# A change to a kernel

A Trainium2 kernel in raw Bass. Each change is traced through the code before it is run; then its result is given, and at the end why.

## The inputs

From the reference program:

~~~python
kernel_name = 'mk_flamingo_gated_d2_seqx_r4_8d3de0'
~~~

The reference program's inputs, by name, type and shape:

~~~text
x: float32 [16, 256, 256]
ctx_1024: float32 [16, 256, 256]
g_xattn: float32 [2]
g_ffn: float32 [2]
L0_xattn_Wq: float32 [256, 256]
L0_xattn_Wk: float32 [256, 256]
L0_xattn_Wv: float32 [256, 256]
L0_ffn_gate_w: float32 [32, 256]
L0_ffn_e_bias: float32 [32]
L0_ffn_up_w: float32 [32, 128, 256]
L0_ffn_down_w: float32 [32, 256, 128]
L0_ffn_shared_up_w: float32 [512, 256]
L0_ffn_shared_down_w: float32 [256, 512]
L1_xattn_wq: float32 [256, 256]
L1_xattn_bq: float32 [256]
L1_xattn_wk: float32 [256, 256]
L1_xattn_bk: float32 [256]
L1_xattn_wv: float32 [256, 256]
L1_xattn_bv: float32 [256]
L1_xattn_wo: float32 [256, 256]
L1_xattn_bo: float32 [256]
L1_ffn_W_fc: float32 [1024, 256]
L1_ffn_W_proj: float32 [256, 1024]
~~~

## The kernel

This version passes the check below. Parts that the changes do not touch are left out, as marked.

~~~python
from contextlib import ExitStack
import numpy as np
import concourse.bass as bass
from concourse import mybir
F32 = mybir.dt.float32
F16 = mybir.dt.float16
I32 = mybir.dt.int32
ALU = mybir.AluOpType
ACT = mybir.ActivationFunctionType
AX_X = mybir.AxisListType.X
P = 128
NB, SEQ, D = 16, 256, 256
# ... lines 13 to 15 left out
TT = T // P
# ... lines 17 to 20 left out
TOP_GROUPS, TOP_K = 4, 6
# ... lines 22 to 88 left out
        eng.wait_ge(self.reader(step), self.read_at(g, step))
class Ring:
    def __init__(self, banks, full, read, order):
        self.banks, self.full, self.read = banks, full, read
        self.place = {step: i for i, step in enumerate(order)}
    def bank(self, step):
        return self.banks[self.place[step] % len(self.banks)]
    def reader(self, step):
        return self.read[self.place[step] % len(self.banks)]
    def wait_free(self, eng, step):
        wait(eng, self.reader(step), self.place[step] // len(self.banks))
    def wait_full(self, eng, step):
        eng.wait_ge(self.full, self.place[step] + 1)
    def wait_read(self, eng, step):
        eng.wait_ge(self.reader(step), self.place[step] // len(self.banks) + 1)
class Events:
    def __init__(self, sem, each=1):
        self.sem, self.each = sem, each
    def at(self, n, k=0):
        return n * self.each + k + 1
def by_slot(steps):
    assert len({at for at, _ in steps}) == len(steps)
    return [step for _, step in sorted(steps)]
def spike_thresholds():
    one = np.float32
    def spikes(drive):
        mem, n = one(0), 0
        for _ in range(STEPS):
            reset = one(mem - one(THRESHOLD) > 0)
            mem = one(BETA) * mem + drive - reset * one(THRESHOLD)
            n += int(mem - one(THRESHOLD) > 0)
        return n
    found = []
    for n in range(1, STEPS + 1):
        none, some = 0, int(np.float32(2 * STEPS * THRESHOLD).view(np.int32))
        while some - none > 1:
            half = (none + some) // 2
            if spikes(np.int32(half).view(np.float32)) >= n:
                some = half
            else:
                none = half
        found.append(float(np.int32(some).view(np.float32)))
    return found
def constants():
    c = np.zeros((P, CCOLS), np.float32)
    def put(name, a):
        o, n = CONSTS[name]
        c[:a.shape[0], o:o + n] = a.reshape(a.shape[0], n)
    half = D // 2
    scale_vec = (np.arange(0, D, 2, dtype=np.float32) + np.float32(0.4 * D)) / np.float32(1.4 * D)
    pos = np.arange(SEQ, dtype=np.float32)
    scale = scale_vec[None, :] ** (pos / np.float32(512.0))[:, None]
    freqs = np.float32(1.0) / np.float32(10000.0) ** (np.arange(half, dtype=np.float32) / np.float32(half))
    angle = pos[:, None] * freqs[None, :]
    undo = np.float32(SR)
    put("cq", (np.cos(angle) * scale * undo).T)
    put("sq", (np.sin(angle) * scale * undo).T)
    put("ck", (np.cos(angle) * (1.0 / scale) * undo).T)
    put("sk", (np.sin(angle) * (1.0 / scale) * undo).T)
    gap = np.concatenate([np.arange(SEQ), np.arange(P)])[None, :] - np.arange(P)[:, None]
    put("decay", np.where(gap >= 0, np.float32(0.96875) ** gap.astype(np.float32), 0) / (SR * SR))
    put("ident", np.eye(P))
    den = np.zeros((P, P))
    den[32 * (np.arange(P) // 32) + HD, np.arange(P)] = 1
    put("den", den)
    put("tri", np.arange(P)[:, None] < np.arange(P)[None, :])
    put("room", np.tile(np.arange(EXPERTS) * ROOM + TILE, (P, 1)))
    put("expert", np.tile(np.arange(EXPERTS), (P, 1)))
    put("full", np.tile(np.arange(NB * SEQ // TILE) * TILE, (P, 1)))
    numbers = np.arange(PASSES)[None, :] * P + np.arange(P)[:, None]
    put("tile", numbers[:, :, None] * np.array([1, TILE])[None, None, :])
    return c
def build(nc, x, ctx, gates, weights0, weights_r, weights1, consts, ebias, bqk, bv, x_mid, ct_mid, xs, ys, den_mid, out):
    with ExitStack() as whole:
        sem = lambda name: whole.enter_context(nc.semaphore(name))
        psum = [whole.enter_context(nc.psum_tensor(f"bank{b}", [P, 512], F32)) for b in range(8)]
        def sb(name, shape, dt=F32, to=whole):
            return to.enter_context(nc.sbuf_tensor(name, shape, dt))
        w1_hi, w1_lo = (sb(f"w1_{n}", [P, WCOLS[1]], F16) for n in ("hi", "lo"))
        table = sb("table", [P, CCOLS])
# ... lines 169 to 174 stand in the diff
        bias_e = sb("bias_e", [P, EXPERTS])
        bias_qk = sb("bias_qk", [P, 4])
        bias_v = sb("bias_v", [P, D])
        def const(name):
            o, n = CONSTS[name]
            return table[:, o:o + n]
        ident = const("ident")
        layer0 = whole.enter_context(ExitStack())
        w0 = sb("w0", [P, WCOLS[0]], to=layer0)
        w_hi, w_lo = (None, w1_hi), (None, w1_lo)
        w_routed = sb("w_routed", [P, (EXPERTS + 1) * 2 * RCOLS], F16, layer0)
        cnt = sb("cnt", [P, EXPERTS], to=layer0)
        over = sb("over", [P, EXPERTS, T * GROUPS // TILE], to=layer0)
        tiles = [sb(f"tiles{n}", [P, 16 + EXPERTS], to=layer0) for n in range(2)]
        begun = sb("begun", [P, PASSES, EXPERTS], to=layer0)
        whose = sb("whose", [P, PASSES], to=layer0)
        start_row = sb("start_row", [P, PASSES, EXPERTS], to=layer0)
        mine = sb("mine", [P, PASSES, EXPERTS], to=layer0)
        tab = sb("tab", [P, PASSES, 3], to=layer0)
        tab_row = sb("tab_row", [1, 3, PASSES * P], I32, layer0)
        bases = sb("bases", [P, EXPERTS], to=layer0)
        zeros = sb("zeros", [P, TILE * ROW_COLS // P], to=layer0)
        mask = sb("mask", [P, GROUPS * TT, EXPERTS], F16, layer0)
        before = sb("before", [P, GROUPS + 1, EXPERTS], F16, layer0)
        rank1 = sb("rank1", [P, GROUPS * TT, EXPERTS], to=layer0)
        def weight(part, name, start, n):
            layer, at, _ = WEIGHTS[name]
            return part[layer][:, at + start:at + start + n]
        loaded = [sem(f"weights_loaded{i}") for i in range(STAGES)]
        consts_in = sem("consts_in")
        tanh_done = sem("tanh_done")
        setup_done = sem("setup_done")
        sent = [sem(f"rows_sent{r}") for r in range(3)]
        stored = [sem(f"y_stored{b}") for b in range(4)]
        y_row_in = sem("y_row_in")
        tab_bank, tab_banks = psum[7], psum[6:8]
        counted, tabled, tab_full, tab_in = (sem(f"t_{n}") for n in ("counted", "tabled", "tab_full", "tab_in"))
        tallied = sem("tallied")
        with ExitStack() as first:
            block = first.enter_context(nc.Block())
            n = STAGE[0]
            @block.sync
            def _(sp):
                for t, src in ((table[:, :], consts), (bias_qk[:, :], bqk),
                               (bias_e[:, :], ebias.partition_broadcast(P)),
                               (bias_v[:, :], bv.partition_broadcast(P)),
                               (gate_in[:, :], gates.partition_broadcast(P))):
                    sp.dma_start(t, src).then_inc(consts_in, 16)
                for s in range(STAGES):
                    sp.dma_start(w0[:, s * n:(s + 1) * n], weights0[:, s * n:(s + 1) * n]).then_inc(loaded[s], 16)
            @block.scalar
            def _(act):
                act.wait_ge(consts_in, 5 * 16)
                nc.scalar.activation(tanh_g[:, :], gate_in[:, :], ACT.Tanh).then_inc(tanh_done, 1)
            @block.vector
            def _(dve):
                nc.vector.memset(minus_half[:, :], -0.5).then_inc(setup_done, 1)
                dve.wait_ge(consts_in, 5 * 16)
                nc.vector.memset(ones16[:, :], 1.0)
                nc.vector.memset(zeros[:, :], 0.0)
                nc.vector.tensor_copy(tri16[:, :], const("tri"))
                nc.vector.tensor_copy(ident16[:, :], ident).then_inc(setup_done, 1)
                dve.wait_ge(tanh_done, 1)
                for k, undo in enumerate((1.0, 1 / SW, 1 / SW, 1 / STEPS)):
                    nc.vector.tensor_scalar(step_of[:, k:k + 1], tanh_g[:, k:k + 1], undo, None, ALU.mult) \
                      .then_inc(setup_done, 1)
        def parts3(a_hi, a_lo, b_hi, b_lo):
            return ((a_hi, b_hi), (a_hi, b_lo), (a_lo, b_hi))
        def product(pe, dst, pairs):
            todo = [ab for a_hi, a_lo, b_hi, b_lo in pairs for ab in parts3(a_hi, a_lo, b_hi, b_lo)]
            for n, (a, b) in enumerate(todo):
                mm = pe.matmul(dst, a, b, start=n == 0, stop=n == len(todo) - 1)
            return mm
        def run(main, *sides):
            never = 1000
            slots = [next(side, never) for side in sides]
            def until(now):
                for n, side in enumerate(sides):
                    while slots[n] <= now:
                        slots[n] = next(side, never)
# ... lines 255 to 266 left out
        with ExitStack() as first:
# ... lines 268 to 306 left out
            slot_row = [sb(f"slot_row{p}", [P, TT, TOP_K], I32, first) for p in range(2)]
# ... lines 308 to 340 left out
            SENT = 16 * TT * TOP_K
# ... lines 342 to 588 left out
            def steps_dve(dve, g):
# ... lines 590 to 690 left out
                def find_slots():
# ... lines 692 to 703 left out
                    V.tensor_scalar(slot_row[p][:, :, :], slot8[:, :, 0:TOP_K], -1.0, None, ALU.add) \
# ... lines 705 to 783 left out
            def steps_pool(pool, g):
                p = g % 2
                def power(k):
                    pool.wait_ge(var_done[k].sem, var_done[k].at(g, 0))
                    pool.wait_ge(normed[k].sem, normed[k].at(g, 0) - 1)
                    nc.gpsimd.tensor_tensor(rstd[k][:, :], var_eps[k][:, :], minus_half[:, :], ALU.pow) \
# ... lines 790 to 806 left out
                return ([(2, power, 0), (K_AT + 7, turn_k), (NORM_AT + 2, power, 1)]
                        + [(SEND_AT + 5 * (tt * TOP_K + k) // 4, send, tt, k) for tt in range(TT) for k in range(TOP_K)])
# ... lines 809 to 816 left out
        with ExitStack() as second:
            y_slot = sb("y_slot", [P, GROUPS * TT, EXPERTS], to=second)
            y_top = sb("y_top", [P, GROUPS * TT, 8], to=second)
            y_at, y_in_step = (sb(n, [P, GROUPS * TT, TOP_K], I32, second) for n in ("y_at", "y_in_step"))
# ... lines 821 to 965 left out
            def _(dve):
                n1 = STAGE[1]
                def y_rows(step):
# ... lines 969 to 978 left out
                    elif step == 5:
                        dve.drain()
                        V.tensor_scalar(y_at[:, :, :], y_top[:, :, 0:TOP_K], -1.0, None, ALU.add)
# ... lines 982 to 1044 left out
        with ExitStack() as second:
# ... lines 1046 to 1126 left out
            y_first = [prob[:, 2 * k:2 * k + 2, :, :].rearrange("p h k q -> p (h k q)") for k in range(TOP_K - 2)] \
# ... lines 1128 to 1454 left out
            def steps_dve(dve, g):
# ... lines 1456 to 1464 left out
                def add_first(b, k):
                    if (b, k) == (0, 0):
                        dve.wait_ge(x_in[0], 16)
                    if k % 4 == 0:
                        dve.wait_ge(y_got[b][k // 4], 2 * min(4, TOP_K - k) * 16)
# ... lines 1470 to 1472 left out
                def add_next(k):
                    if k == 0:
                        dve.wait_ge(x_in[1], 16)
                    if k % 4 == 0:
                        dve.wait_ge(y_next_got[k // 4], TT * min(4, TOP_K - k) * 16)
# ... lines 1478 to 1500 left out
                def moments_x():
                    if g == 1:
                        dve.drain()
                    else:
                        for s in y_added[g % 2]:
                            dve.wait_ge(s, 32 * TOP_K * (g // 2))
# ... lines 1507 to 1564 left out
                def add_attention(n):
                    tail.wait_full(dve, (n, "wo"))
                    V.scalar_tensor_tensor(out=x_of(n), in0=tail.bank((n, "wo"))[:, :].rearrange("p (q d) -> p q d", q=2),
                                           scalar=step_of[:, 2:3], in1=x_of(n), op0=ALU.mult, op1=ALU.add) \
                     .then_inc(tail.reader((n, "wo")), 1)
                def moments_of_f(n):
                    tail.wait_read(dve, (n, "wo"))
                    wait(dve, normed_f.sem, normed_f.at(n) - 1)
                    moments_of(x_of(n), PAIR, moments_f, var_eps_f, var_f)
                def normalise_f(n):
                    dve.wait_ge(rsqrt_f.sem, rsqrt_f.at(n))
                    if n > 0:
                        tail.wait_full(dve, (n - 1, "f"))
                    for k in range(PAIR):
                        ins = V.tensor_scalar(xn_f[:, k, :], x_of(n)[:, k, :], moments_f[:, k, 0:1], rstd_f[:, k:k + 1],
                                              ALU.subtract, ALU.mult)
                    ins.then_inc(normed_f.sem, 1)
                def low_f(n):
                    dve.wait_ge(f_high.sem, f_high.at(n))
                    V.scalar_tensor_tensor(out=xf_lo[:, :, :].rearrange("p d q -> p (d q)"), in0=tail.bank((n, "f"))[:, :],
                                           scalar=SX, in1=xf_hi[:, :, :].rearrange("p d q -> p (d q)"),
                                           op0=ALU.mult, op1=ALU.subtract).then_inc(tail.reader((n, "f")), 1)
                def low_hid(n, i):
                    dve.wait_ge(hid_high.sem, hid_high.at(n, i))
                    V.tensor_tensor(hid_lo[:, i % 2, :], hid[:, i % 2, :], hid_hi[:, i % 2, :], ALU.subtract) \
                     .then_inc(hid_low.sem, 1)
                def count(n):
                    dve.wait_ge(down_done.sem, down_done.at(n, UPS - 1))
                    V.tensor_scalar(spikes[:, :], acc[:, :], LEAST_DRIVE[0] * (SW * SF), None, ALU.is_ge)
                    for least in LEAST_DRIVE[1:]:
                        dve.drain()
                        ins = V.scalar_tensor_tensor(out=spikes[:, :], in0=acc[:, :], scalar=least * (SW * SF),
                                                     in1=spikes[:, :], op0=ALU.is_ge, op1=ALU.add)
                    ins.then_inc(counted.sem, 1)
                def add_spikes(n):
                    dve.wait_ge(counted.sem, counted.at(n))
                    V.scalar_tensor_tensor(out=x_of(n), in0=spikes[:, :].rearrange("p (q d) -> p q d", q=2),
                                           scalar=step_of[:, 3:4], in1=x_of(n), op0=ALU.mult, op1=ALU.add) \
                     .then_inc(fired.sem, 1)
                places = FRONT if g else FRONT0
                steps = ([(places[f"k{m}"] + 2, low_qk, m, 0) for m in range(2)]
                         + [(places[f"v{n}"] + 1, add_bias_v, n) for n in range(2)])
                if g == 0:
                    xs0, qs0, xs1, qs1 = (FRONT0[s] for s in ("xs0", "qs0", "xs1", "qs1"))
                    steps += [(xs0 - 3 + .1 * k, add_first, 0, k) for k in range(TOP_K)]
                    steps += [(xs0 - 2, moments_first, 0), (xs0 - 1, normalise_first, 0), (xs0 + 1, low_first, 0)]
                    steps += [(xs0 + 1.2 + .1 * k, add_first, 1, k) for k in range(4)]
                    steps += [(qs0 + 1, low_q_first, 0)]
                    steps += [(xs1 - 4 + .1 * k, add_first, 1, k) for k in range(4, TOP_K)]
                    steps += [(xs1 - 3, moments_first, 1), (xs1 - 1, normalise_first, 1), (xs1 + 1, low_first, 1),
                              (qs1 + 1.5, low_q_first, 1)]
                else:
                    if g == 1:
                        steps += [((9, 9.5, 11, 11.5, 13, 13.2)[k], add_next, k) for k in range(TOP_K)]
                    steps += ([(norm_at(g), moments_x), (norm_at(g) + 4, normalise)]
                              + [(FRONT[f"x{dt}"] + 1, low_x, dt) for dt in range(DT)]
                              + [(FRONT[f"q{m}"] + 1.5, low_qk, m, 2) for m in range(2)])
                for n, late in sequences(g):
                    steps += ([(MAX_AT + 2 * j + 1 + late, row_maxima, n, j) for j in pairs]
                              + [(TURN_AT + 2 + late, low_max, n), (MIXED + 3 + late, invert, n), (DIVIDE + late, divide, n),
                                 (DIVIDE + 2 + late, low_att, n), (WO_AT + 1 + late, add_attention, n),
                                 (WO_AT + 1 + late, moments_of_f, n), (WO_AT + 3.5 + late, normalise_f, n),
                                 (F_AT + 1.5 + late, low_f, n)]
                              + [(UP_AT + 2 * i + 3 + late, low_hid, n, i) for i in range(UPS)]
                              + [(COUNT_AT + late, count, n), (FIRED_AT + late, add_spikes, n)])
                return steps
            @block.vector
            def _(dve):
                for t in k_stack:
                    ins = V.memset(t[:, :, :], SM)
                ins.then_inc(preset, 1)
                for t in v_one:
                    ins = V.memset(t[:, :, :, HD:], 1.0)
                ins.then_inc(preset, 1)
                turns(dve, steps_dve)
            def add_routed(pool, g, k, tt):
                if k == 0:
                    pool.wait_ge(x_in[g % NXT], 16 * (g // NXT + 1))
                else:
                    pool.wait_ge(y_added[g % 2][tt // 2], 32 * (TOP_K * ((g - 2) // 2) + k))
# ... lines 1645 to 1659 stand in the diff
                    nc.gpsimd.tensor_tensor(rstd[:, tts], var_eps[:, tts], minus_half[:, 0:PAIR], ALU.pow).then_inc(rsqrt.sem, 1)
                def power_x():
                    pool.wait_ge(var_done.sem, var_done.at(norms(g)))
                    nc.gpsimd.tensor_tensor(rstd[:, :], var_eps[:, :], minus_half[:, :], ALU.pow).then_inc(rsqrt.sem, 1)
                def power_f(n):
                    pool.wait_ge(var_f.sem, var_f.at(n))
                    nc.gpsimd.tensor_tensor(rstd_f[:, :], var_eps_f[:, :], minus_half[:, 0:PAIR], ALU.pow) \
                      .then_inc(rsqrt_f.sem, 1)
                if g == 0:
                    first = [(gather_first, k, 2 * b + tt) for b in range(PAIR) for k in range(TOP_K) for tt in range(2)]
                    then = [(gather_next, k, tt) for k in range(TOP_K) for tt in range(TT)]
                    order = first[:17] + [(power_first, 0)] + first[17:] + then[:4] + [(power_first, 1)] + then[4:]
                    steps = [(.25 * i, *step) for i, step in enumerate(order)]
                else:
                    steps = [(norm_at(g) + 1, power_x)]
                if 0 < g < GROUPS - 1:
                    steps += [(norm_at(g) - 2 + 3 * k + .75 * tt, add_routed, pool, g + 1, k, tt)
                              for k in range(TOP_K) for tt in range(TT)]
                for n, late in sequences(g):
                    steps += [(WO_AT + 2 + late, power_f, n)]
                return steps
            @block.gpsimd
            def _(pool):
                for s in stored:
                    pool.wait_ge(s, 16 * (TILES // 4) // len(stored))
                pool.wait_ge(y_row_in, 1)
                turns(pool, steps_pool)
def kernel(**inputs):
    import concourse.bacc as _bacc
    from concourse.bass_utils import run_bass_kernel_spmd as _run
    a = {k: np.asarray(v) for k, v in inputs.items()}
    def tokens(v):
        return np.ascontiguousarray(v.reshape(GROUPS, TT, P, D).transpose(0, 2, 1, 3))
    def rows(w, cols=None):
        w = w if cols is None else w[:, cols]
        return w.reshape(DT, P, -1).transpose(1, 0, 2).reshape(P, -1)
    def up(w):
        return w.reshape(-1, P, DT, P).transpose(3, 0, 2, 1).reshape(P, -1)
    def down(w):
        return w.reshape(D, -1, P).transpose(2, 1, 0).reshape(P, -1)
    halves = np.concatenate([np.arange(0, D, 2), np.arange(1, D, 2)])
    by_place = np.arange(D).reshape(HEADS // 2, 2, HD).transpose(1, 2, 0).reshape(D)
    wo = a["L1_xattn_wo"].reshape(4, 4, HD, D).transpose(1, 2, 0, 3)
    wo_rows = np.zeros((4, 2 * HD, 4, D), np.float32)
    wo_rows[:, :HD] = wo
    wo_rows[0, HD, 0] = a["L1_xattn_bo"]
    packed = (
        [rows(a["L0_xattn_Wq"], halves), rows(a["L0_xattn_Wk"], halves), rows(a["L0_xattn_Wv"]),
         rows(a["L0_ffn_gate_w"].T),
         up(a["L0_ffn_shared_up_w"]), down(a["L0_ffn_shared_down_w"])],
        [rows(a["L1_xattn_wq"], by_place), rows(a["L1_xattn_wk"], by_place), rows(a["L1_xattn_wv"]),
         wo_rows.reshape(P, 4 * D), up(a["L1_ffn_W_fc"]), down(a["L1_ffn_W_proj"])],
    )
    for ws, n in zip(packed, WCOLS):
        ws.append(np.zeros((P, n - sum(w.shape[1] for w in ws)), np.float32))
    routed = np.concatenate([up(a["L0_ffn_up_w"].reshape(EXPERTS * P, D)).reshape(P, EXPERTS, DT * P),
                             a["L0_ffn_down_w"].transpose(2, 0, 1)], axis=2)
    routed = routed.reshape(P, EXPERTS // AT_ONCE, AT_ONCE * RCOLS).transpose(1, 0, 2)
    bqk = np.stack([a[n][by_place].reshape(2, P) for n in ("L1_xattn_bq", "L1_xattn_bk")]).reshape(4, P).T
    arrays = {
        "x": tokens(a["x"]), "ctx": a["ctx_1024"].reshape(GROUPS, T, DT, P).transpose(0, 3, 2, 1),
        "gates": np.stack([a["g_xattn"], a["g_ffn"]], axis=1).reshape(4),
        "weights0": np.concatenate(packed[0], axis=1), "weights_r": routed, "weights1": np.concatenate(packed[1], axis=1),
        "consts": constants(),
        "ebias": a["L0_ffn_e_bias"], "bqk": bqk, "bv": a["L1_xattn_bv"],
    }
    arrays = {f"in_{k}": np.ascontiguousarray(v) for k, v in arrays.items()}
    nc = _bacc.Bacc("TRN2", target_bir_lowering=False, num_devices=1)
    aps = [nc.dram_tensor(k, v.shape, F32, kind="ExternalInput").ap() for k, v in arrays.items()]
    x_mid = nc.dram_tensor("x_mid", (GROUPS, P, TT, D), F32, kind="Internal").ap()
    ct_mid = nc.dram_tensor("ct_mid", (GROUPS, P, 2 * DT * T), F16, kind="Internal").ap()
    xs = nc.dram_tensor("xs", (EXPERTS * ROOM, ROW_COLS), F32, kind="Internal").ap()
    ys = nc.dram_tensor("ys", (TILES * TILE, D), F32, kind="Internal").ap()
    out = nc.dram_tensor("out_x", (GROUPS, P, TT, D), F32, kind="ExternalOutput").ap()
    den_mid = nc.dram_tensor("den_mid", (PAIR, 4, 4 * SEQ), F32, kind="Internal").ap()
    build(nc, *aps, x_mid, ct_mid, xs, ys, den_mid, out)
    r = _run(nc, [arrays], core_ids=[0])
    got = r.results[0]["out_x"]
    return got.reshape(GROUPS, P, TT, D).transpose(0, 2, 1, 3).reshape(NB, SEQ, D)
~~~

## The check

Each version is built for the chip and then run in the instruction-level simulator with its race detector on. The run must end, and the outputs must be finite and agree with the reference within bounds. A version can fail by a data race, a semaphore race, a deadlock, NaN or inf, wrong values, a read of memory that it has not written, or a refusal by the build. The simulator fills memory that was never written with NaN and refuses most reads of bytes that still belong to an earlier tile.

## Change 1, to the kernel above

~~~diff
--- before.py
+++ after.py
@@ -169,6 +169,7 @@
         tri16, ones16, ident16 = (sb(f"{n}16", [P, P], F16) for n in ("tri", "ones", "ident"))
         y_row = sb("y_row", [P, GROUPS * TT, TOP_K], I32)
         minus_half = sb("minus_half", [P, TT])
+        rested = sb("rested", [P, 2 * TT * TOP_K])
         gate_in = sb("gate_in", [P, 4])
         tanh_g = sb("tanh_g", [P, 4])
         step_of = sb("step_of", [P, 4])
@@ -1645,15 +1646,20 @@
                 nc.gpsimd.indirect_dma_start(x_tok[g % NXT][:, tt, :], None, ys[:, :],
                                              bass.IndirectOffsetOnAxis(y_row[:, g * TT + tt, k:k + 1], axis=0),
                                              compute_op=ALU.add).then_inc(y_added[g % 2][tt // 2], 16)
+            def rest(n):
+                nc.gpsimd.tensor_copy(rested[:, n:n + 1], minus_half[:, 0:1])
             def steps_pool(pool, g):
                 def gather_first(k, tt):
                     nc.gpsimd.indirect_dma_start(y_first[k][:, tt * D:(tt + 1) * D], None, ys[:, :],
                                                  bass.IndirectOffsetOnAxis(y_row[:, tt, k:k + 1], axis=0)) \
                       .then_inc(y_got[tt // 2][k // 4], 16)
+                    if (tt // 2, k) > (0, 1):
+                        rest(TT * k + tt)
                 def gather_next(k, tt):
                     nc.gpsimd.indirect_dma_start(y_next[k][:, tt * D:(tt + 1) * D], None, ys[:, :],
                                                  bass.IndirectOffsetOnAxis(y_row[:, TT + tt, k:k + 1], axis=0)) \
                       .then_inc(y_next_got[k // 4], 16)
+                    rest(TT * (TOP_K + k) + tt)
                 def power_first(b):
                     tts = slice(2 * b, 2 * b + 2)
                     pool.wait_ge(var_done.sem, var_done.at(norms(0, b)))
~~~

### Trace

1. Hunk 1 adds the SBUF tensor `rested`, `[P, 2 * TT * TOP_K]` F32, in the `whole` stack between `minus_half` and `gate_in`. Hunk 2 adds `rest(n)`, a GpSimd `tensor_copy` from `minus_half[:, 0:1]` into column `n` of `rested`. It calls it after most `gather_first` DMAs with `n = TT*k + tt`, and after every `gather_next` with `n = TT*(TOP_K+k) + tt`. No semaphore, PSUM bank or wait count is altered.

2. Shapes. `tokens` reshapes to `(GROUPS, TT, P, D)`, and `first` calls `gather_first` with `2 * b + tt` for b in 0..1 and tt in 0..1, so the indices are 0..3. The slices `y_first[k][:, tt*D:(tt+1)*D]` and `prob[:, 2*k:2*k+2]` are unchanged. `x_tok[...][:, tt, :]` with `y_added[g % 2][tt // 2]` for all tt and a `PAIR` of halves agrees with TT = 4. TOP_K is 6, so `rested` has 48 columns, 192 bytes per partition.

3. Does an index leave the tensor or repeat? For `gather_first`: k=0, tt=2 gives 2; k=2, tt=0 gives 8; k=5, tt=3 gives 23. For `gather_next`: k=0, tt=0 gives 24; k=3, tt=1 gives 37; k=5, tt=3 gives 47. The last column is 47, in bounds. The two ranges 0..23 and 24..47 do not overlap, and each (k, tt) pair occurs once under `if g == 0`. No column is written twice, so no write-after-write exists between the copies.

4. The condition `(tt // 2, k) > (0, 1)` is a tuple comparison. (0,0) and (0,1) are false; (0,2) is true; (1,0) is true. Four gathers have no copy after them, leaving columns 0, 1, 4 and 5 unwritten. Does anything read them? The diff adds no read of `rested` at all, and the name is new, so no NaN can leave through it.

5. Who writes `minus_half[:, 0:1]`? `nc.vector.memset(minus_half[:, :], -0.5).then_inc(setup_done, 1)` in the first block on VectorE. Is Pool ordered after it by the time of the first copy? The Pool block here begins with `pool.wait_ge(s, 16 * (TILES // 4) // len(stored))` for each `stored` semaphore and `pool.wait_ge(y_row_in, 1)`. Those follow the whole of layer 0, where Pool already reads `minus_half` in `power`, after `var_done`. The memset precedes every later VectorE instruction, including the one whose increment led to that `power`; layer 1 is also a later block. The printed code has no second writer of `minus_half`, so reads from Pool conflict with nothing.

6. Neighbours on the Pool queue. Before a copy stands an indirect DMA reading `y_row` and `ys` and writing `y_first` or `y_next`; after it another DMA or `power_first`. The copy touches neither those buffers nor `rstd`. The Trainium skill's GPSIMD page warns that consecutive Pool instructions are no barrier between the cores, which matters when one reads another's output; here no Pool instruction reads `rested`. Closed by disjoint bytes.

7. Increment counts. For b=0, k=0, `add_first` waits for `2 * min(4, 6) * 16 = 128`: four k times two tt DMAs, 8*16 = 128. For k=4 it is 2*2*16 = 64. `y_next_got[0]` needs 4*4*16 = 256, from 16 DMAs. The copies have no `then_inc`, so no wait can be met by them.

8. Can a copy block? It has no wait. The `order` list is still `first[:17]`, `power_first` 0, the remainder of `first`, four of `then`, `power_first` 1, the remainder of `then`. The queue advances through each copy, so `power_first` is only later in time. VectorE waits on semaphores rather than elapsed time. The shared SBUF port can delay a copy but the lock is released at the instruction's end, so no cycle appears.

9. Legality: SBUF to SBUF, F32 to F32, `[128,1]` on both sides, `tensor_copy` on GpSimd. The SBUF page names it among measured Pool copies. PSUM is not involved. Address shift: 192 bytes is a multiple of 32, so later tensors keep their alignment of 4 or 32 bytes.

10. Space: growth is 192 bytes per partition, held through every block. The full total needs left-out allocations, so it cannot be formed; no printed line shows an overflow.

11. Forecast: the riskiest new access is the Pool read of `minus_half`, closed by the memset long before the `stored` waits and by no later writer. Unread, distinct columns of `rested` close the writes. The remaining doubt is the unseen SBUF total. A pass is expected.

Verdict before the run: it passes the check (chance of passing: 90 in 100).

### Result

The version passed the check. It also gave the right result on a Trainium2 chip.

## Why change 1 passed

A near version failed with a data race:

~~~text
RaceCondition: Single-core race (core 0)
READ(pause) without proper synchronization with prior op WRITE(pause) which is Pool instruction #454, but this READ is only synchronized with Pool instructions through #453.
Prior Instruction I-29926 :  PL Memset out=[dt.float32@pause_set:[[2, 128], [1, 2]]] mode=Const constant=0 
Current Instruction I-29947 :  PL TensorCopy out=[dt.float32@pause_set:[[2, 128], [1, 1]]] in=[dt.float32@pause_set+1:[[2, 128], [1, 1]]] 
~~~

From that version to this one:

~~~diff
--- before.py
+++ after.py
@@ -170,5 +170,5 @@
         y_row = sb("y_row", [P, GROUPS * TT, TOP_K], I32)
         minus_half = sb("minus_half", [P, TT])
-        pause = sb("pause", [P, 2])
+        rested = sb("rested", [P, 2 * TT * TOP_K])
         gate_in = sb("gate_in", [P, 4])
         tanh_g = sb("tanh_g", [P, 4])
@@ -1647,6 +1647,6 @@
                                              bass.IndirectOffsetOnAxis(y_row[:, g * TT + tt, k:k + 1], axis=0),
                                              compute_op=ALU.add).then_inc(y_added[g % 2][tt // 2], 16)
-            def rest():
-                nc.gpsimd.tensor_copy(pause[:, 0:1], pause[:, 1:2])
+            def rest(n):
+                nc.gpsimd.tensor_copy(rested[:, n:n + 1], minus_half[:, 0:1])
             def steps_pool(pool, g):
                 def gather_first(k, tt):
@@ -1655,10 +1655,10 @@
                       .then_inc(y_got[tt // 2][k // 4], 16)
                     if (tt // 2, k) > (0, 1):
-                        rest()
+                        rest(TT * k + tt)
                 def gather_next(k, tt):
                     nc.gpsimd.indirect_dma_start(y_next[k][:, tt * D:(tt + 1) * D], None, ys[:, :],
                                                  bass.IndirectOffsetOnAxis(y_row[:, TT + tt, k:k + 1], axis=0)) \
                       .then_inc(y_next_got[k // 4], 16)
-                    rest()
+                    rest(TT * (TOP_K + k) + tt)
                 def power_first(b):
                     tts = slice(2 * b, 2 * b + 2)
@@ -1687,5 +1687,4 @@
             @block.gpsimd
             def _(pool):
-                nc.gpsimd.memset(pause[:, :], 0.0)
                 for s in stored:
                     pool.wait_ge(s, 16 * (TILES // 4) // len(stored))
~~~

The place most likely to break was the operands of the copy added on the Pool queue. `nc.gpsimd.tensor_copy(rested[:, n:n + 1], minus_half[:, 0:1])` reads bytes that VectorE wrote in the first block with `nc.vector.memset(minus_half[:, :], -0.5).then_inc(setup_done, 1)`, long before the `stored` waits. No printed line writes them again. Each call also writes its own column of `rested`: 2 to 3 and 6 to 23 with 0, 1, 4, 5 skipped, then 24 to 47.

The near version shows what the choice of source prevents. Its Pool block ran `nc.gpsimd.memset(pause[:, :], 0.0)` and then `nc.gpsimd.tensor_copy(pause[:, 0:1], pause[:, 1:2])` on the same queue with no wait on the memset. The message names that pair: Memset I-29926 as the write and TensorCopy I-29947 as the read, synchronised only through Pool instruction #453, while the write is #454. The deciding rule comes from the message: Pool queue order alone does not order a read after a write.

The near version also sent every copy to `pause[:, 0:1]`. Whether repeated writes there would be reported was not run on its own; the separate columns remove that question.

The trace in hindsight. The forecast was right. Step 5 decided it for the source, with step 3 for distinct destination columns. Step 6 closed Pool-to-Pool hazards on disjoint bytes, which is exactly what the near version lacked. Steps 5 and 10 rested partly on left-out lines: other writers of `minus_half` and the SBUF total. The pass settles that the 192 added bytes fit and that the checker found no conflicting writer.

To carry over. When a filler instruction is added to the Pool queue, check that its source was written and synchronised before, not by an unwaited Pool instruction, and check whether its calls share destination bytes.
